# Gated long-convolution block with layer norms and a spiking squared-ReLU feed-forward

A Trainium2 kernel in raw Bass, and a series of changes to it. Each change is traced through the code, then its result is given.

The first phase walks 32 groups of 8 channels: the tensor engine projects keys, queries and values and convolves, while the vector engine multiplies each group by `vbuf` in `times_v` and into `qy` in `times_q`. The second phase walks 16 batch entries through output projection, layer norm, a squared-ReLU feed-forward, spike counts and a second layer norm. Most matmul operands are split into high and low fp16 halves, written by the scalar, pool and vector engines, and one `arena` is laid out again for the second phase. All order between engines comes from explicit semaphores, most of whose counts name a group, a batch entry or a tile.

## The inputs

The reference program's inputs, by name, type and shape:

~~~text
L0_attn_u: float32 [16, 512, 256]
L0_attn_Wq: float32 [256, 256]
L0_attn_bq: float32 [256]
L0_attn_Wk: float32 [256, 256]
L0_attn_bk: float32 [256]
L0_attn_Wv: float32 [256, 256]
L0_attn_bv: float32 [256]
L0_attn_k_kernel: float32 [256, 512]
L0_attn_k_D: float32 [256]
L0_attn_ssm_kernel: float32 [256, 512]
L0_attn_D: float32 [256]
L0_attn_Wo: float32 [256, 256]
L0_attn_bo: float32 [256]
L0_ffn_W_fc: float32 [1024, 256]
L0_ffn_W_proj: float32 [256, 1024]
~~~

## The kernel

This version passes the check below. Parts that the changes do not touch are left out, as marked.

~~~python
from contextlib import ExitStack
import concourse.bass as bass
from concourse import mybir
ALU = mybir.AluOpType
ACT = mybir.ActivationFunctionType
F32 = mybir.dt.float32
F16 = mybir.dt.float16
BF16 = mybir.dt.bfloat16
I32 = mybir.dt.int32
AX = mybir.AxisListType
P = 128
B, L, D, F = 16, 512, 256, 1024
NI = L // P
DT = D // P
FT = F // P
TOK = B * L
COL = NI * B
CH = 32
NC = D // CH
G = 8
GPC = CH // G
NG = D // G
HG = G // 2
HP = P // 2
QP = P // 4
ROWS = P + D * 2 * L
NCOPY = 16
SLICE = G * 2 * L
AHEAD = 8
NKP = 2 * AHEAD
NU = 8
UP = TOK // NU
BOTH = 4
PIECES = 2
EPS = 1e-5
X1S = 2.0 ** 10
cW, cK1, cK2, cF, cP, cH, cLK, cLV, cBK, cBV, cL1 = range(11)
NST = 11
# ... lines 39 to 60 left out
def build(nc, uT, u, wcat, wk_n, wv_n, bias, bo, k1, k2, kd1, kd2, woT, wfT, wpT, out):
    theta = spike_thresholds()
    STAIRS = 2 * len(theta)
    w16_dram = nc.dram_tensor("w16_dram", [P, NC, 2, DT * 3 * CH], F16, kind="Internal").ap()
    ksplit_dram = nc.dram_tensor("ksplit_dram", [2, D * 2 * L], F16, kind="Internal").ap()
    kpad_dram = nc.dram_tensor("kpad_dram", [2, NCOPY, ROWS], F16, kind="Internal").ap()
    with ExitStack() as ctx:
        def sb(name, shape, dt):
            return ctx.enter_context(nc.sbuf_tensor(name, shape, dt))
        def sem(name):
            return ctx.enter_context(nc.semaphore(name))
        qy = sb("qy", [P, D * COL], F32)
        ident = sb("ident", [P, P], F32)
        ident16 = sb("ident16", [P, P], BF16)
        part_max = sb("part_max", [P, 16], F32)
        all_max = sb("all_max", [P, 16], F32)
        u_maxima = sb("u_maxima", [P, NU + 2], F32)
        u_max = sb("u_max", [P, 1], F32)
        data_max = sb("data_max", [P, 4], F32)
        w_scale = sb("w_scale", [P, 6], F32)
        w_unscale = sb("w_unscale", [P, 6], F32)
        d_scale = sb("d_scale", [P, 3], F32)
        d_unscale = sb("d_unscale", [P, 3], F32)
        relu_scale = sb("relu_scale", [P, 1], F32)
        scratch = sb("scratch", [P, 16], F32)
        read_factor = sb("read_factor", [P, 8], F32)
        stair_at = sb("stair_at", [P, 8], F32)
        cell = sb("cell", [P, 2], F32)
        eps = sb("eps", [P, NI], F32)
        half_neg = sb("half_neg", [P, NI], F32)
        KB = 256
        arena = sb("arena", [P, 628 * KB // 4], F32)
        at = [0]
        def part(kb, dt, pattern=None, **dims):
            a = arena[:, int(at[0]):int(at[0] + kb * KB)]
            at[0] += kb * KB
            if dt != F32:
                a = a.bitcast(dt)
            return a.rearrange(pattern, **dims) if pattern else a
# ... lines 100 to 111 left out
        T = part(8 * 8, F16, "p (k c a n) -> p k c a n", k=8, c=HG, a=2)
# ... lines 113 to 115 left out
        at[0] = t_at + 4 * 8 * KB
        k_st = part(8, F32, "p (c t n) -> p c t n", c=2, t=DT)
        ksplit = part(8, F16, "p (c t a n) -> p c t a n", c=2, t=DT, a=2)
        w_st = part(6, F32, "p (c x) -> p c x", c=NC)
        wn_st = part(4, F32, "p (c t n) -> p c t n", c=2, t=DT)
        kd_st = part(0.25, F32)[:, 0:2 * DT].rearrange("p (c t) -> p c t", c=2)
        at[0] = 0
        wf16 = part(8, F16, "p (a t n) -> p a t n", a=2, t=DT)
        wp16 = part(8, F16, "p (a t n) -> p a t n", a=2, t=FT)
        at[0] = 20 * KB
        stage_at = at[0]
        wf_st = part(8, F32, "p (t n) -> p t n", t=DT)
        wp_st = part(8, F32, "p (t n) -> p t n", t=FT)
        at[0] = stage_at
        h_square = part(8, F32, "p (r n) -> p r n", r=4)
        h16 = part(16, F16, "p (a f n) -> p a f n", a=2, f=FT)
        yT = part(4, F32, "p (t n) -> p t n", t=DT)
        wo = part(2, F32, "p (t n) -> p t n", t=DT)
        bo_b = part(1, F32)
        sum1 = part(4, F32, "p (i n) -> p i n", i=NI)
        u_bo = part(8, F32, "p (r i n) -> p r i n", r=2, i=NI)
# ... lines 137 to 148 left out
        ps = ctx.enter_context(nc.psum_tensor("ps", [P, 8, 512], F32))
        PA = ps[:, 0:4, :]
        PAS = (PA, ps[:, 4:8, :])
        PC1 = ps[:, 4:6, :]
        PC2 = ps[:, 6:8, :]
        PT = ps[:, 0:2, :]
        PW = ps[:, 2:4, :]
        PN = PW.rearrange("p a (i n) -> p (a i) n", n=D)
        PH = ps[:, 4:6, :]
        PD = ps[:, 6:8, :]
        ld_k, ld_w, ld_b, ld_wf, ld_wp, ld_wo = (sem(n) for n in ("ld_k", "ld_w", "ld_b", "ld_wf", "ld_wp", "ld_wo"))
        ld_u = [sem(f"ld_u{n}") for n in range(NU)]
        id_zero, id_done, part_max_done, all_max_done = (
            sem(n) for n in ("id_zero", "id_done", "part_max_done", "all_max_done"))
        u_maxima_done, u_max_done, scales1, scale_u, scales2 = (
            sem(n) for n in ("u_maxima_done", "u_max_done", "scales1", "scale_u", "scales2"))
        part_max2_done, all_max2_done, scales3 = (sem(n) for n in ("part_max2_done", "all_max2_done", "scales3"))
        vlink = sem("vlink")
        w_scaled, w_hi, w_lo, f_hi, f_lo = (sem(n) for n in ("w_scaled", "w_hi", "w_lo", "f_hi", "f_lo"))
        u_hi, u_lo, u_scaled, u_lo_pool = (sem(n) for n in ("u_hi", "u_lo", "u_scaled", "u_lo_pool"))
        kpad_zero, kpad_hi, kpad_lo, kpad_head, ksplit_out, w16_out = (
            sem(n) for n in ("kpad_zero", "kpad_hi", "kpad_lo", "kpad_head", "ksplit_out", "w16_out"))
        kpad_out = [sem(f"kpad_out{n}") for n in range(NKP)]
        t_in = [sem(f"t_in{n}") for n in range(4)]
        t2_in = [sem(f"t2_in{n}") for n in range(4)]
        t2_zero = sem("t2_zero")
        t_zero, c1_masked, c2_masked, c2_copied = (
            sem(n) for n in ("t_zero", "c1_masked", "c2_masked", "c2_copied"))
        c1_copied = [sem(f"c1_copied{n}") for n in range(2)]
        c1_half, c2_half, c2_widened, causal_done = (
            sem(n) for n in ("c1_half", "c2_half", "c2_widened", "causal_done"))
        ld_wcur, ld_wnext, wcur_ready = (sem(n) for n in ("ld_wcur", "ld_wnext", "wcur_ready"))
        proj, proj_read, k_hi, k_lo = (sem(n) for n in ("proj", "proj_read", "k_hi", "k_lo"))
        kv_ready, kv_hi, kv_lo, y_ready = (sem(n) for n in ("kv_ready", "kv_hi", "kv_lo", "y_ready"))
        ld_u_seq = [sem(f"ld_u_seq{n}") for n in range(2)]
        u_bo_ready, y_seq_ready, y_turned, yT_ready, wo_done = (
            sem(n) for n in ("u_bo_ready", "y_seq_ready", "y_turned", "yT_ready", "wo_done"))
        sum1_ready, moments1_ready, root1_ready, shift1_ready, x1_ready = (
            sem(n) for n in ("sum1_ready", "moments1_ready", "root1_ready", "shift1_ready", "x1_ready"))
        sum2_ready, moments2_ready, root2_ready, shift2_ready, out_ready = (
            sem(n) for n in ("sum2_ready", "moments2_ready", "root2_ready", "shift2_ready", "out_ready"))
        moments = [sem(f"moments{n}") for n in range(2)]
        var_eps_ready = [sem(f"var_eps_ready{n}") for n in range(2)]
        x_turned, x_hi, x_lo, up_done, relu_ready = (
            sem(n) for n in ("x_turned", "x_hi", "x_lo", "up_done", "relu_ready"))
        square_ready, h_hi, h_lo, down_done, stair, counts_turned = (
# ... lines 195 to 197 left out
        GC = G * COL
        u_st = qy[:, :].rearrange("p (t n) -> p t n", t=DT)
        y_by_token = qy[:, :].rearrange("p (d i b) -> p i d b", d=D, i=NI)
        POOL_PIECES = (5, 7)
        def quarter_of(a, quarter):
            return a.rearrange("p (m b) -> p m b", b=B)[:, :, 4 * quarter:4 * quarter + 4]
        def dense(a):
            return a.rearrange("p (m b) -> p m b", b=4)
        def group_in(buf, s):
            nth = s % GPC
            return buf[:, :, nth] if s % PAIR < GPC else buf[:, nth]
        def keys_of(s):
            return group_in(kbuf, s).rearrange("p q (m b) -> p q m b", b=4)
        def by_quarter(a):
            return a.rearrange("p (m q b) -> p q m b", q=GPC, b=4)
        def windows1_of(s, half):
            return T[:, s % 2 * 2 + half]
        def windows2_of(s, half):
            return T[:, 4 + s % 2 * 2 + half].rearrange("p (t c) a n -> p t (c a) n", t=2)
        def shifted(windows):
            t = windows.rearrange("p c a n -> p (c a) n")
            return t[HP:P, :, HP:L], t[0:HP, :, 0:L - HP]
        def widened(windows, n):
            return windows[n:2 * n, :, :, n:L], windows[0:n, :, :, 0:L - n]
        PAIR = 2 * GPC
        def phase1(eng, step):
            with eng.Fori(0, NC // 2 - 1) as pair:
                for s in range(PAIR):
                    step(s, pair * PAIR, True)
            last = (NC // 2 - 1) * PAIR
            for s in range(PAIR):
                step(s, last, s < GPC)
        @block.sync
        def _(sp):
# ... lines 232 to 239 left out
            def spread(g):
                at, n = g * SLICE, SLICE // 16
                for conv in range(2):
                    src = ksplit_dram[conv, at:at + SLICE].rearrange("(r n) -> r n", n=n)
                    dst = kpad_dram[conv, :, P + at:P + at + SLICE].rearrange("k (r n) -> r k n", n=n)
                    sp.dma_start(dst, src.unsqueeze(1).to_broadcast([16, NCOPY, n])).then_inc(kpad_out[g % NKP], 16)
# ... lines 246 to 262 left out
            def load_w(chunk, dst, done):
                sp.dma_start(dst.rearrange("p a t x -> p (a t x)"),
                             w16_dram[:, chunk:chunk + 1].rearrange("p c a x -> p (c a x)")).then_inc(done, 16)
            sp.wait_ge(w16_out, 16)
            load_w(0, wcur, ld_wcur)
            load_w(1, wnext, ld_wnext)
            sp.wait_ge(kpad_zero, 1)
            sp.dma_start(kpad_dram[:, :, 0:P].rearrange("c k n -> (c k) n"), zeros[0:2 * NCOPY, :]).then_inc(kpad_head, 16)
            sp.wait_ge(ksplit_out, 32)
            for g in range(3):
                spread(g)
            sp.wait_ge(kpad_head, 16)
            for conv, g in ((0, 0), (0, 1), (1, 0)):
                for half in range(2):
# ... lines 277 to 279 left out
            def load_windows2(g, half):
                if g >= 2:
                    sp.wait_ge(c2_half, 2 * (g - 2) + half + 1)
                load_windows(1, half, g)
            for half in range(2):
                load_windows2(1, half)
            for s in range(NG):
                chunk = s // GPC + 2
                if s % GPC == 0 and chunk < NC:
                    sp.wait_ge(wcur_ready, 2 * (chunk - 1))
                    load_w(chunk, wnext, ld_wnext)
                if s + AHEAD < NG:
                    spread(s + AHEAD)
                if s + 2 < NG:
                    for half in range(2):
                        sp.wait_ge(c1_half, 2 * s + half + 1)
                        load_windows(0, half, s + 2)
                if 0 < s < NG - 1:
                    for half in range(2):
                        load_windows2(s + 1, half)
                if s == NG - 3:
                    sp.dma_start(wf_st, wfT.rearrange("(t p) n -> p t n", p=P)).then_inc(ld_wf, 16)
                if s == NG - 2:
                    sp.dma_start(wp_st, wpT.rearrange("(t p) n -> p t n", p=P)).then_inc(ld_wp, 16)
            sp.dma_start(wo, woT.rearrange("(t p) n -> p t n", p=P)).then_inc(ld_wo, 16)
            sp.dma_start(bo_b[:, 0:D], bo.partition_broadcast(P)).then_inc(ld_wo, 16)
            sp.wait_ge(c2_half, 2 * (NG - 1))
            def load_u(b, r):
                sp.dma_start(u_bo[:, r], u[bass.ds(b * NI, NI)].rearrange("i p n -> p i n")).then_inc(ld_u_seq[r], 16)
            def store(b, r):
                sp.wait_ge(out_ready, b + 1)
                sp.dma_start(out[bass.ds(b * NI, NI)].rearrange("i p n -> p i n"), out_buf[:, r]).then_inc(stored[r], 16)
            def next_u(b, r):
                sp.wait_ge(sum1_ready, b - 1)
                load_u(b, r)
            load_u(0, 0)
# ... lines 316 to 327 left out
            for r in range(2):
                sp.wait_ge(stored[r], 16 * (B // 2))
        @block.scalar
        def _(act):
# ... lines 332 to 335 left out
            def as_pairs(dst, src):
                return dst.bitcast(F32), src.bitcast(F32)
            act.wait_ge(id_done, 2)
            nc.scalar.activation(*as_pairs(causal, step_st), ACT.Copy).then_inc(causal_done, 1)
            act.wait_ge(scales1, 1)
            nc.scalar.activation(w_st, w_st, ACT.Copy, scale=w_scale[:, cW:cW + 1]).then_inc(w_scaled, 1)
            act.wait_ge(w_scaled, 1)
            nc.scalar.activation(w16[:, :, 0], w_st, ACT.Copy).then_inc(w_hi, 1)
            for c in range(2):
                nc.scalar.activation(k_st[:, c], k_st[:, c], ACT.Copy,
                                     scale=w_scale[:, cK1 + c:cK1 + c + 1]).then_inc(w_scaled, 1)
            for c in range(2):
                act.wait_ge(w_scaled, c + 2)
                nc.scalar.activation(ksplit[:, c, :, 0], k_st[:, c], ACT.Copy).then_inc(kpad_hi, 1)
            act.wait_ge(w_lo, 1)
            act.wait_ge(w_hi, 1)
# ... lines 352 to 367 left out
            def k_part(g):
                act.wait_ge(proj_read, GPC * (g // GPC + 1))
                if g >= 1:
                    act.wait_ge(c1_half, 2 * (g - 1) + 2)
                nc.scalar.activation(by_quarter(k16[:, 0]), keys_of(g), ACT.Copy).then_inc(k_hi, 1)
            def copy_windows(s, g, half):
                act.wait_ge(c1_masked, 2 * g + half + 1)
                nc.scalar.activation(*as_pairs(*shifted(windows1_of(s, half))), ACT.Copy).then_inc(c1_copied[half], 1)
            def copy_windows2(g, half):
                act.wait_ge(c2_widened, 2 * g + half + 1)
                nc.scalar.activation(*as_pairs(*widened(windows2_of(g, half), HP)), ACT.Copy).then_inc(c2_copied, 1)
# ... lines 379 to 396 left out
            def y_turn(i):
                act.wait_ge(y_turned, i + 1)
                nc.scalar.activation(yT, PT, ACT.Copy).then_inc(yT_ready, 1)
            def norm(half, i, r):
                src, dst = (sum1, x1[:, r]) if half == 0 else (x2, out_buf[:, r])
                act.wait_ge((shift1_ready, shift2_ready)[half], i + 1)
                for j in range(NI):
                    last = nc.scalar.activation(dst[:, j], src[:, j], ACT.Identity, bias=neg_mean[:, half, j:j + 1],
                                                scale=inv_root[:, half, j:j + 1])
                last.then_inc((x1_ready, out_ready)[half], 1)
            def x_turn(i, r):
                act.wait_ge(x_turned, i + 1)
                nc.scalar.activation(x16[:, r, 0], PT, ACT.Copy, scale=X1S).then_inc(x_hi, 1)
            def hidden_relu(i, f):
                act.wait_ge(up_done, i * FT + f + 1)
                if not isinstance(i, int) or i >= 1:
                    act.wait_ge(square_ready, i * FT + f - FT + 1)
                nc.scalar.activation(relu_h[:, f], PH[:, f % 2], ACT.Relu, scale=read_factor[:, 4:5]).then_inc(relu_ready, 1)
            def hidden_hi(i, f):
                act.wait_ge(square_ready, i * FT + f + 1)
                nc.scalar.activation(h16[:, 0, f], h_square[:, f % 4], ACT.Copy).then_inc(h_hi, 1)
            HI_LAG = 3
            def body(i, r, left, turn=None):
                first = isinstance(i, int) and i == 0
                if not first:
                    act.wait_ge(down_done, i * 2)
                for f in range(FT + HI_LAG):
                    if f < FT:
                        hidden_relu(i, f)
                    if f >= HI_LAG:
                        hidden_hi(i, f - HI_LAG)
                if left > 1:
                    y_turn(i + 2)
                if left:
                    if not first:
                        act.wait_ge(sum2_ready, i)
                    norm(0, i + 1, 1 - r)
                    x_turn(i + 1, 1 - r)
                if not first:
                    if turn is not None:
                        act.wait_ge(stored[1 - r], 16 * turn)
                    norm(1, i - 1, 1 - r)
            act.wait_ge(y_ready, NG)
            nc.scalar.activation(y_seq[:, 0], y_by_token[:, :, :, 0], ACT.Copy).then_inc(y_seq_ready, 1)
            y_turn(0)
            act.wait_ge(scales3, 1)
            nc.scalar.activation(wf16[:, 0], wf_st, ACT.Copy, scale=w_scale[:, cF:cF + 1]).then_inc(f_hi, 1)
            nc.scalar.activation(wp16[:, 0], wp_st, ACT.Copy, scale=w_scale[:, cP:cP + 1]).then_inc(f_hi, 1)
            y_turn(1)
            norm(0, 0, 0)
            x_turn(0, 0)
            body(0, 0, 2)
            body(1, 1, 2)
# ... lines 450 to 459 left out
        def _(pool):
# ... lines 461 to 464 left out
            nc.gpsimd.memset(eps[:, :], EPS).then_inc(id_zero, 1)
            pool.wait_ge(id_zero, 4)
            nc.gpsimd.affine_select(out=ident[:, :], in_=ident[:, :], compare_op=ALU.not_equal, fill=1.0,
                                    base=0, pattern=[[-1, P]], channel_multiplier=1).then_inc(id_done, 1)
            nc.gpsimd.affine_select(out=step_st, in_=step_st, compare_op=ALU.is_ge, fill=0.0,
                                    base=0, pattern=[[1, P]], channel_multiplier=-1).then_inc(id_done, 1)
            pool.wait_ge(id_done, 1)
            nc.gpsimd.tensor_copy(ident16[:, :], ident[:, :]).then_inc(id_done, 1)
            pool.wait_ge(part_max_done, 1)
            nc.gpsimd.partition_all_reduce(all_max[:, 0:NST], part_max[:, 0:NST], P, bass.bass_isa.ReduceOp.max
                                           ).then_inc(all_max_done, 1)
            pool.wait_ge(w_hi, 1)
            nc.gpsimd.tensor_tensor(w16[:, :, 1], w_st, w16[:, :, 0], ALU.subtract).then_inc(w_lo, 1)
            for c in range(2):
                pool.wait_ge(kpad_hi, c + 1)
                nc.gpsimd.tensor_tensor(ksplit[:, c, :, 1], k_st[:, c], ksplit[:, c, :, 0], ALU.subtract
                                        ).then_inc(kpad_lo, 1)
            pool.wait_ge(u_maxima_done, 1)
            nc.gpsimd.partition_all_reduce(u_max[:, :], u_maxima[:, NU:NU + 1], P, bass.bass_isa.ReduceOp.max
                                           ).then_inc(u_max_done, 1)
            def k_part(s, g):
                pool.wait_ge(k_hi, g + 1)
                nc.gpsimd.tensor_tensor(by_quarter(k16[:, 1]), keys_of(s), by_quarter(k16[:, 0]),
                                        ALU.subtract).then_inc(k_lo, 1)
            def step(s, base, more):
                pool.wait_ge(kv_hi, base + s + 1)
                nc.gpsimd.tensor_tensor(kv16[:, s % 2, 1], kv, kv16[:, s % 2, 0], ALU.subtract).then_inc(kv_lo, 1)
                if not (isinstance(base, int) and base + s == NG - 1):
                    k_part(s + 1, base + s + 1)
            def split_u(n):
                pool.wait_ge(u_hi, n + 1)
                cols = slice(n * UP, (n + 1) * UP)
                nc.gpsimd.tensor_tensor(u16[:, 1, :, cols], u_st[:, :, cols], u16[:, 0, :, cols], ALU.subtract
                                        ).then_inc(u_lo_pool, 1)
# ... lines 499 to 501 left out
            phase1(pool, step)
            pool.wait_ge(part_max2_done, 1)
            nc.gpsimd.partition_all_reduce(all_max[:, cF:cF + 3], part_max[:, cF:cF + 3], P, bass.bass_isa.ReduceOp.max
                                           ).then_inc(all_max2_done, 1)
            def gather(i, r):
                if not isinstance(i, int) or i >= 2:
                    pool.wait_ge(y_turned, i - 1)
                nc.gpsimd.tensor_copy(y_seq[:, r], y_by_token[:, :, :, bass.ds(i, 1)].rearrange("p i d b -> p i (d b)")
                                      ).then_inc(y_seq_ready, 1)
            def add_bo(i, r, nth):
                pool.wait_ge(ld_u_seq[r], 16 * nth)
                nc.gpsimd.tensor_tensor(u_bo[:, r], u_bo[:, r],
                                        bo_b[:, 0:D].unsqueeze(1).to_broadcast([P, NI, D]), ALU.add
                                        ).then_inc(u_bo_ready, 1)
            def h_part(i, f):
                pool.wait_ge(h_hi, i * FT + f + 1)
                nc.gpsimd.tensor_tensor(h16[:, 1, f], h_square[:, f % 4], h16[:, 0, f], ALU.subtract).then_inc(h_lo, 1)
            def root(half, i):
                pool.wait_ge((moments1_ready, moments2_ready)[half], i + 1)
                nc.gpsimd.tensor_tensor(var_eps[:, half], mean_var[:, half, :, 1], eps[:, :], ALU.add
                                        ).then_inc(var_eps_ready[half], 1)
                pool.wait_ge(var_eps_ready[half], i + 1)
                nc.gpsimd.tensor_tensor(inv_root[:, half], var_eps[:, half], half_neg[:, :], ALU.pow
                                        ).then_inc((root1_ready, root2_ready)[half], 1)
            pool.wait_ge(ld_wo, 32)
            add_bo(0, 0, 1)
            pool.wait_ge(y_ready, NG)
            pool.wait_ge(y_seq_ready, 1)
            gather(1, 1)
            root(0, 0)
            add_bo(1, 1, 1)
            gather(2, 0)
            def body(i, r, nth, left, first=False):
                if left:
                    root(0, i + 1)
                for f in range(FT):
                    h_part(i, f)
                if not first:
                    root(1, i - 1)
                if left > 1:
                    add_bo(i + 2, r, nth)
                if left > 2:
                    gather(i + 3, 1 - r)
# ... lines 545 to 553 left out
        def _(pe):
            def project(quarter, n, banks=PA, before=0):
                if not isinstance(n, int) or n > before:
                    pe.wait_ge(proj_read, n - before)
                for b in range(4 * quarter, 4 * quarter + 4):
                    for i in range(NI):
# ... lines 560 to 562 left out
                        for t in range(DT):
                            for x, w in ((0, 0), (0, 1), (1, 0)):
# ... lines 565 to 567 left out
                                k += 1
                last.then_inc(proj, 1)
            def convolve(half, out, data, taps, done):
                for c in range(HG):
# ... lines 572 to 590 left out
            def conv1(s, g):
                pe.wait_ge(k_lo, g + 1)
                if not isinstance(g, int) or g >= 2:
                    pe.wait_ge(kv_ready, g - 1)
                for half in range(2):
                    pe.wait_ge(c1_copied[half], g + 1)
                    convolve(half, PC1[:, s % 2], k16, lambda c, a: windows1_of(s, half)[:, c, a], c1_half)
# ... lines 598 to 605 left out
            def step(g):
# ... lines 607 to 610 left out
                if g == 0:
                    pe.wait_ge(proj_read, GPC)
                conv1(g, g)
                if g:
# ... lines 615 to 632 left out
            FIRST = GPC
# ... lines 634 to 636 left out
                pair_of_steps(nth)
            conv2(NG - 1, NG - 1)
            def turn(src, done):
                for i in range(NI):
                    for t in range(DT):
                        last = nc.tensor.transpose(PT[:, t, i * P:(i + 1) * P], src[:, i, t * P:(t + 1) * P],
                                                   ident[:, :])
                last.then_inc(done, 1)
            def turn_y(i, r):
                pe.wait_ge(y_seq_ready, i + 1)
                if not isinstance(i, int) or i >= 2:
                    pe.wait_ge(x_lo, i - 1)
                    pe.wait_ge(x_hi, i - 1)
                turn(y_seq[:, r], y_turned)
            def project_out(i):
                pe.wait_ge(yT_ready, i + 1)
                if not isinstance(i, int) or i >= 1:
                    pe.wait_ge(sum1_ready, i)
                if not isinstance(i, int) or i >= 3:
                    pe.wait_ge(sum2_ready, i - 2)
                for j in range(NI):
                    for t in range(DT):
                        last = nc.tensor.matmul(PW[:, j // 2, (j % 2) * D:(j % 2 + 1) * D], yT[:, t, j * P:(j + 1) * P],
                                                wo[:, t], start=(t == 0), stop=(t == DT - 1))
                last.then_inc(wo_done, 1)
            def turn_x(i, r, y_before=True):
                pe.wait_ge(x1_ready, i + 1)
                if y_before:
                    pe.wait_ge(yT_ready, i + 2)
                turn(x1[:, r], x_turned)
            def up(i, r, parts):
                pe.wait_ge(x_hi, i + 1)
                pe.wait_ge(x_lo, i + 1)
                for f in parts:
                    if not (isinstance(i, int) and i == 0 and f < 2):
                        pe.wait_ge(relu_ready, i * FT + f - 1)
                    k = 0
                    for t in range(DT):
                        for w, x in ((0, 0), (0, 1), (1, 0)):
                            last = nc.tensor.matmul(PH[:, f % 2], wf16[:, w, t, f * P:(f + 1) * P], x16[:, r, x, t],
                                                    start=(k == 0), stop=(k == 3 * DT - 1))
                            k += 1
                    last.then_inc(up_done, 1)
            def down_part(t, f, h, w, first, last):
                return nc.tensor.matmul(PD[:, t], wp16[:, w, f, t * P:(t + 1) * P], h16[:, h, f], start=first, stop=last)
            def down_first(i):
                if not isinstance(i, int) or i >= 1:
                    pe.wait_ge(stair, i * STAIRS)
                for f in range(FT):
                    pe.wait_ge(h_hi, i * FT + f + 1)
                    for t in range(DT if f < BOTH else 1):
                        for w in range(2):
                            down_part(t, f, 0, w, f == 0 and w == 0, False)
                for f in range(FT):
                    pe.wait_ge(h_lo, i * FT + f + 1)
                    last = down_part(0, f, 1, 0, False, f == FT - 1)
                last.then_inc(down_done, 1)
            def down_second(part):
                for f in range(BOTH, FT) if part == 0 else range(FT):
                    for h, w in ((0, 0), (0, 1)) if part == 0 else ((1, 0),):
                        last = down_part(1, f, h, w, False, f == FT - 1 and h == 1)
                if part:
                    last.then_inc(down_done, 1)
            def turn_counts(i, left):
                pe.wait_ge(stair, i * STAIRS + STAIRS)
                if left:
                    pe.wait_ge(sum1_ready, i + 3)
                for j in range(NI):
                    for t in range(DT):
                        last = nc.tensor.matmul(PN[:, j, t * P:(t + 1) * P], spike_count[:, t * L + j * P:t * L + (j + 1) * P],
                                                ident16[:, :], start=True, stop=True)
                last.then_inc(counts_turned, 1)
            def body(i, r, left):
                if left:
                    project_out(i + 1)
                up(i, r, range(0, 4))
                if not (isinstance(i, int) and i == 0):
                    turn_counts(i - 1, left)
                up(i, r, range(4, FT))
                if left > 1:
                    turn_y(i + 2, r)
                down_first(i)
                down_second(0)
                if left:
                    turn_x(i + 1, 1 - r, left > 1)
                down_second(1)
            pe.wait_ge(id_done, 3)
            turn_y(0, 0)
            pe.wait_ge(ld_wo, 32)
            project_out(0)
            turn_y(1, 1)
            turn_x(0, 0)
            pe.wait_ge(f_lo, 2)
            pe.wait_ge(f_hi, 2)
            body(0, 0, 2)
            with pe.Fori(0, B // 2 - 2) as pair:
                body(pair * 2 + 1, 1, 2)
                body(pair * 2 + 2, 0, 2)
            body(B - 3, 1, 2)
            body(B - 2, 0, 1)
            body(B - 1, 1, 0)
            turn_counts(B - 1, 0)
        @block.vector
        def _(dve):
            links = [0]
            def link(ins):
                links[0] += 1
                ins.then_inc(vlink, 1)
                dve.wait_ge(vlink, links[0])
# ... lines 746 to 758 left out
            def max_abs(dst, src, axis=AX.XY):
                link(nc.vector.tensor_reduce(dst, src, axis, ALU.max, apply_absolute_value=True))
            def max_of_row_sums(col, src, n):
                link(nc.vector.tensor_reduce(scratch[:, 0:n], src, AX.X, ALU.add, apply_absolute_value=True))
                max_abs(part_max[:, col:col + 1], scratch[:, 0:n], AX.X)
# ... lines 764 to 804 left out
            def split_u(n):
                dve.wait_ge(u_hi, n + 1)
                cols = slice(n * UP, (n + 1) * UP)
                nc.vector.scalar_tensor_tensor(u16[:, 1, :, cols], u_st[:, :, cols], d_scale[:, 0:1], u16[:, 0, :, cols],
                                               ALU.mult, ALU.subtract).then_inc(u_lo, 1)
            def tiles_of(banks, s):
                return banks.rearrange("p i (b x) -> p x (i b)", b=4)[:, s * CH:(s + 1) * CH]
            def bias_of(chunk, s):
                b = bias_b[:, bass.ds(chunk, 1), s].rearrange("p c d -> p (c d)")
                return b.to_broadcast([P, CH, NI * 4])
# ... lines 815 to 824 left out
            def read_keys_queries(quarter, r, n, chunk, banks=PA):
                dve.wait_ge(proj, n + 1)
                read_scaled(0, kbuf, quarter, r, chunk, banks)
                dst = quarter_of(qy[:, bass.ds(chunk * CH * COL, CH * COL)], quarter)
                nc.vector.tensor_tensor(dst.rearrange("p (d i) b -> p d i b", i=NI),
                                        tiles_of(banks, 2).rearrange("p d (i b) -> p d i b", b=4),
                                        bias_of(chunk, 2).rearrange("p d (i b) -> p d i b", b=4), ALU.add)
            def read_values(quarter, r, chunk, banks=PA):
                read_scaled(1, vbuf, quarter, r, chunk, banks).then_inc(proj_read, 1)
                if quarter == GPC - 1 and chunk + 1 < NC:
                    dve.wait_ge(ld_wnext, 16 * (chunk + 1))
                    nc.vector.tensor_copy(wcur, wnext).then_inc(wcur_ready, 2)
            def read_projection(quarter, r, n, chunk, banks=PA):
                read_keys_queries(quarter, r, n, chunk, banks)
                read_values(quarter, r, chunk, banks)
# ... lines 840 to 859 left out
            def windows2(g):
                if g == 0:
                    dve.wait_ge(t2_zero, 2)
                def widen(half):
                    dve.wait_ge(c2_masked, 2 * g + half + 1)
                    nc.vector.tensor_copy(*widened(windows2_of(g, half), QP)).then_inc(c2_widened, 1)
                for half in range(2):
                    mask(1, g, g, half)
                for half in range(2):
                    widen(half)
# ... lines 870 to 889 left out
            def times_v(s, g, n):
                dve.wait_ge(c1_half, 2 * g + 2)
                dve.wait_ge(proj_read, n)
                if not isinstance(g, int) or g >= 1:
                    dve.wait_ge(kv_lo, g)
                nc.vector.tensor_tensor(by_quarter(kv), by_quarter(PC1[:, s % 2]),
                                        group_in(vbuf, s).rearrange("p q (m b) -> p q m b", b=4), ALU.mult
                                        ).then_inc(kv_ready, 1)
            def times_q(s, g):
                dve.wait_ge(c2_half, 2 * g + 2)
                q = qy[:, bass.ds(g * GC, GC)]
                nc.vector.scalar_tensor_tensor(q, PC2[:, s % 2], read_factor[:, 3:4], q, ALU.mult, ALU.mult
                                               ).then_inc(y_ready, 1)
            def step(s, base, more, chunk, first=False):
                g = base + s
                if more:
                    dve.wait_ge(k_lo, g + 1)
                    read_keys_queries(s % GPC, (s // GPC + 1) % 2, g + GPC, chunk + s // GPC + 1)
                times_v(s, g, base + (s // GPC + 1) * GPC)
                if more:
                    dve.wait_ge(kv_ready, g + 1)
                    read_values(s % GPC, (s // GPC + 1) % 2, chunk + s // GPC + 1)
                if g:
                    times_q((s - 1) % PAIR, g - 1)
                windows2(g)
                if g + 2 < NG:
                    windows1((s + 2) % PAIR, g + 2)
            for s in range(PAIR):
                step(s, 0, True, 0, True)
            for pair in range(1, NC // 2 - 1):
                for s in range(PAIR):
                    step(s, pair * PAIR, True, pair * 2)
            for s in range(PAIR):
                step(s, NG - PAIR, s < GPC, NC - 2)
                if s == PAIR - 2:
                    dve.wait_ge(ld_wf, 16)
                    max_abs(part_max[:, cF:cF + 1], wf_st)
            dve.wait_ge(ld_wp, 16)
            max_abs(part_max[:, cP:cP + 1], wp_st)
            nc.vector.tensor_scalar(part_max[:, cH:cH + 1], part_max[:, cF:cF + 1], part_max[:, cF:cF + 1], D * D * 1.001,
                                    ALU.mult, ALU.mult).then_inc(part_max2_done, 1)
            times_q(PAIR - 1, NG - 1)
            dve.wait_ge(all_max2_done, 1)
            pow2(w_scale[:, 3:6], w_unscale[:, 3:6], all_max[:, 3:6], scratch[:, 0:3])
            b32 = relu_scale[:, :].bitcast(I32)
            link(nc.vector.tensor_scalar(b32, w_scale[:, cH:cH + 1].bitcast(I32), 1, None, ALU.logical_shift_right))
            link(nc.vector.tensor_scalar(b32, b32, float(127 << 22), None, ALU.add))
            link(nc.vector.tensor_scalar(b32, b32, 0x7F800000, None, ALU.bitwise_and))
            link(nc.vector.tensor_scalar(read_factor[:, 4:5], relu_scale[:, :], w_unscale[:, cF:cF + 1], 1.0 / X1S, ALU.mult, ALU.mult))
            link(nc.vector.tensor_scalar(scratch[:, 0:1], relu_scale[:, :], relu_scale[:, :], w_scale[:, cP:cP + 1], ALU.mult, ALU.mult))
            for n, edge in enumerate(theta):
                last = nc.vector.tensor_scalar(stair_at[:, n:n + 1], scratch[:, 0:1], edge, None, ALU.mult)
            last.then_inc(scales3, 1)
            dve.wait_ge(f_hi, 1)
            nc.vector.scalar_tensor_tensor(wf16[:, 1], wf_st, w_scale[:, cF:cF + 1], wf16[:, 0],
                                           ALU.mult, ALU.subtract).then_inc(f_lo, 1)
            dve.wait_ge(f_hi, 2)
            nc.vector.scalar_tensor_tensor(wp16[:, 1], wp_st, w_scale[:, cP:cP + 1], wp16[:, 0],
                                           ALU.mult, ALU.subtract).then_inc(f_lo, 1)
            def norm_factors(half, i, src):
                dve.wait_ge((sum1_ready, sum2_ready)[half], i + 1)
                for j in range(NI):
                    last = nc.vector.bn_stats(bn_parts[:, half, j], src[:, j])
                last.then_inc(moments[half], 1)
                dve.wait_ge(moments[half], i + 1)
                nc.vector.memset(cell[:, half:half + 1], 0.0)
                for j in range(NI):
                    last = nc.vector.bn_aggr(mean_var[:, half, j], bn_parts[:, half, j])
                last.then_inc((moments1_ready, moments2_ready)[half], 1)
            def norm_shift(half, i):
                dve.wait_ge((root1_ready, root2_ready)[half], i + 1)
                nc.vector.scalar_tensor_tensor(neg_mean[:, half], mean_var[:, half, :, 0], -1.0, inv_root[:, half], ALU.mult, ALU.mult
                                               ).then_inc((shift1_ready, shift2_ready)[half], 1)
            def first_sum(i, r):
                dve.wait_ge(wo_done, i + 1)
                dve.wait_ge(u_bo_ready, i + 1)
                if not isinstance(i, int) or i >= 1:
                    dve.wait_ge(x1_ready, i)
                nc.vector.tensor_tensor(sum1.rearrange("p i n -> p (i n)"), PW.rearrange("p a n -> p (a n)"),
                                        u_bo[:, r].rearrange("p i n -> p (i n)"), ALU.add).then_inc(sum1_ready, 1)
                norm_factors(0, i, sum1)
            def split_x(i, r):
                dve.wait_ge(x_hi, i + 1)
                nc.vector.scalar_tensor_tensor(x16[:, r, 1], PT, X1S, x16[:, r, 0], ALU.mult, ALU.subtract
                                               ).then_inc(x_lo, 1)
            def square(i, f):
                dve.wait_ge(relu_ready, i * FT + f + 1)
                if not (isinstance(i, int) and i == 0 and f < 4):
                    dve.wait_ge(h_lo, i * FT + f - 3)
                nc.vector.tensor_tensor(h_square[:, f % 4], relu_h[:, f], relu_h[:, f], ALU.mult).then_inc(square_ready, 1)
            def spikes(i, half, edges):
                dve.wait_ge(down_done, i * 2 + half + 1)
# ... lines 982 to 989 left out
            def second_sum(i, r, first):
                dve.wait_ge(counts_turned, i + 1)
                if not first:
                    dve.wait_ge(out_ready, i)
                nc.vector.scalar_tensor_tensor(x2.rearrange("p i n -> p (i n)"), PN.rearrange("p i n -> p (i n)"), 1.0 / len(theta),
                                               x1[:, r].rearrange("p i n -> p (i n)"), ALU.mult, ALU.add
                                               ).then_inc(sum2_ready, 1)
                norm_factors(1, i, x2)
            first_sum(0, 0)
            norm_shift(0, 0)
            split_x(0, 0)
            def body(i, r, first, last):
                if not last:
                    first_sum(i + 1, 1 - r)
                for f in range(FT):
                    square(i, f)
                    if f == 2 and not last:
                        norm_shift(0, i + 1)
                if not first:
                    second_sum(i - 1, 1 - r, isinstance(i, int) and i == 1)
                spikes(i, 0, range(0, len(theta)))
                if not first:
                    norm_shift(1, i - 1)
                if not last:
                    split_x(i + 1, 1 - r)
                spikes(i, 1, range(0, len(theta)))
# ... lines 1016 to 1024 left out
def kernel(**inputs):
# ... lines 1026 to 1041 left out
    for name, a in arrays.items():
        ins[f"in_{name}"] = np.ascontiguousarray(a)
        args.append(nc.dram_tensor(f"in_{name}", a.shape, mybir.dt.from_np(a.dtype), kind="ExternalInput").ap())
    args.append(nc.dram_tensor("out", (B * NI, P, D), F32, kind="ExternalOutput").ap())
# ... lines 1046 to 1049 left out
~~~

## The check

Each version is built for the chip and then run in the instruction-level simulator with its race detector on. The run must end, and the outputs must be finite and agree with the reference within bounds. A version can fail by a data race (a PSUM bank conflict among them), a semaphore race, a deadlock, NaN or inf, wrong values, a read of memory that it has not written, or a refusal by the build. The simulator fills memory that was never written with NaN and refuses most reads of bytes that still belong to an earlier tile.

## Change 1, to the kernel above

~~~diff
--- before.py
+++ after.py
@@ -682,6 +682,9 @@
             def down_first(i):
                 if not isinstance(i, int) or i >= 1:
                     pe.wait_ge(stair, i * STAIRS)
+                else:
+                    pe.wait_ge(f_lo, 2)
+                    pe.wait_ge(f_hi, 2)
                 for f in range(FT):
                     pe.wait_ge(h_hi, i * FT + f + 1)
                     for t in range(DT if f < BOTH else 1):
@@ -707,7 +710,7 @@
                                                 ident16[:, :], start=True, stop=True)
                 last.then_inc(counts_turned, 1)
             def body(i, r, left):
-                if left:
+                if left and not (isinstance(i, int) and i == 0):
                     project_out(i + 1)
                 up(i, r, range(0, 4))
                 if not (isinstance(i, int) and i == 0):
@@ -725,9 +728,10 @@
             pe.wait_ge(ld_wo, 32)
             project_out(0)
             turn_y(1, 1)
+            project_out(1)
             turn_x(0, 0)
-            pe.wait_ge(f_lo, 2)
-            pe.wait_ge(f_hi, 2)
+            pe.wait_ge(f_lo, 1)
+            pe.wait_ge(f_hi, 1)
             body(0, 0, 2)
             with pe.Fori(0, B // 2 - 2) as pair:
                 body(pair * 2 + 1, 1, 2)
~~~

The change issues `project_out(1)` ahead of `turn_x(0, 0)` instead of inside the first `body`, and moves the waits for the second `f_lo` and `f_hi` counts into `down_first(0)`. Two things are to be checked: whether `project_out(1)` overwrites `PW` only after `first_sum(0, 0)` has read it, and whether counts of 1 on `f_lo` and `f_hi` cover both halves of `wf16` that `up` reads.

`project_out(1)` is called with `i` = 1, so the tensor engine waits for `yT_ready` 2 and `sum1_ready` 1 before its matmuls write `PW`. The instruction in `first_sum(0, 0)` that reads `PW` is the one that carries `.then_inc(sum1_ready, 1)`. It needs `wo_done` 1 from `project_out(0)` and `u_bo_ready` 1, and `y_turn(1)` waits for `turn_y(1, 1)`; both tensor-engine calls are issued before `project_out(1)`, and no other printed wait in front of these instructions on the scalar, vector or pool queue needs `project_out(1)`. The overwrite follows the read without a circle, and `body(0, 0, 2)` skips its call, so `wo_done` still rises once per batch entry.

The scalar engine writes `wf16[:, 0]` and then `wp16[:, 0]`, each with one `f_hi`; the vector engine writes `wf16[:, 1]` and then `wp16[:, 1]`, each with one `f_lo`. The Trainium skill's PSUM page calls both queues strict FIFO, so counts of 1 mean both halves of `wf16`, all that `up` reads of the weights.

`wp16` is first read in `down_first(0)`, whose `else` branch waits for 2 and 2. `h16` covers `wp_st` only from `hidden_hi(0, 0)`, behind a `square_ready` issued after the `wp16` subtraction.

Verdict: it passes the check.

Result: the version passed the check.

## Change 2, to the kernel above

~~~diff
--- before.py
+++ after.py
@@ -924,6 +924,7 @@
                 if s == PAIR - 2:
                     dve.wait_ge(ld_wf, 16)
                     max_abs(part_max[:, cF:cF + 1], wf_st)
+            times_q(PAIR - 2, NG - 2)
             dve.wait_ge(ld_wp, 16)
             max_abs(part_max[:, cP:cP + 1], wp_st)
             nc.vector.tensor_scalar(part_max[:, cH:cH + 1], part_max[:, cF:cF + 1], part_max[:, cF:cF + 1], D * D * 1.001,
@@ -942,9 +943,6 @@
             last.then_inc(scales3, 1)
             dve.wait_ge(f_hi, 1)
             nc.vector.scalar_tensor_tensor(wf16[:, 1], wf_st, w_scale[:, cF:cF + 1], wf16[:, 0],
-                                           ALU.mult, ALU.subtract).then_inc(f_lo, 1)
-            dve.wait_ge(f_hi, 2)
-            nc.vector.scalar_tensor_tensor(wp16[:, 1], wp_st, w_scale[:, cP:cP + 1], wp16[:, 0],
                                            ALU.mult, ALU.subtract).then_inc(f_lo, 1)
             def norm_factors(half, i, src):
                 dve.wait_ge((sum1_ready, sum2_ready)[half], i + 1)
@@ -997,6 +995,9 @@
                 norm_factors(1, i, x2)
             first_sum(0, 0)
             norm_shift(0, 0)
+            dve.wait_ge(f_hi, 2)
+            nc.vector.scalar_tensor_tensor(wp16[:, 1], wp_st, w_scale[:, cP:cP + 1], wp16[:, 0],
+                                           ALU.mult, ALU.subtract).then_inc(f_lo, 1)
             split_x(0, 0)
             def body(i, r, first, last):
                 if not last:
~~~

The change adds a `times_q(PAIR - 2, NG - 2)` call after the last loop of steps and moves the `wp16` low-half subtraction behind `norm_shift(0, 0)`. Two things are to be checked: whether each group of `qy` is multiplied by its `PC2` result exactly once, with one `y_ready` increment per group, and whether the engines can reach the later `f_lo` increment with `wp_st` still intact.

In `step`, `if g:` runs `times_q((s - 1) % PAIR, g - 1)` for `g` = 1 to 31, which covers groups 0 to 30 and brings `y_ready` to 31. The added call is group 30 again and brings it to 32. The closing `times_q(PAIR - 1, NG - 1)` brings it to 33 for 32 groups.

The scalar engine passes `act.wait_ge(y_ready, NG)` at 32 and copies `y_by_token[:, :, :, 0]`, which spans all 256 channels of `qy`. Group 31, channels 248 to 255, is still to be written by the closing call, which waits only for `c2_half` 64. Nothing orders that write against the copy: a data race on `qy`. Group 30 is also multiplied twice, which spoils values, but outputs are compared only after the run ends, so the race is met first.

The later `f_lo` is reachable: `norm_shift(0, 0)` needs `project_out(0)` and the pool's `add_bo(0, 0, 1)` and `root(0, 0)`, none of which waits for the second `f_lo`, and `f_hi` 2 precedes `y_turn(1)`. `wp_st` lies under `h16[:, 0]`, first written after `up`, behind `pe.wait_ge(f_lo, 2)`.

Verdict: it fails with a data race.

Result: the version failed with a data race.

~~~text
RaceCondition: Single-core race (core 0)
WRITE(qy) without proper synchronization with prior op READ(qy) which is Activation instruction #212, but this WRITE is only synchronized with Activation instructions through #211.
Prior Instruction I-1008 : ACT Activation wait:S[y_ready]>=32 out=[dt.float32@arena_set+16128:[[40192, 128], [1, 1024]]] in=[dt.float32@qy_set:[[16384, 128], [16, 4], [64, 256]], 0, 1, 0] func=ActivationFunctionType.Copy  update:S[y_seq_ready]++1
[cut]
~~~

## Change 3, to the kernel above

~~~diff
--- before.py
+++ after.py
@@ -907,7 +907,6 @@
                     read_keys_queries(s % GPC, (s // GPC + 1) % 2, g + GPC, chunk + s // GPC + 1)
                 times_v(s, g, base + (s // GPC + 1) * GPC)
                 if more:
-                    dve.wait_ge(kv_ready, g + 1)
                     read_values(s % GPC, (s // GPC + 1) % 2, chunk + s // GPC + 1)
                 if g:
                     times_q((s - 1) % PAIR, g - 1)
~~~

The change removes the vector engine's wait on `kv_ready` between `times_v` and `read_values` in `step`. Two things are to be checked: whether the read of `vbuf` in `times_v` is ordered before `read_values` writes those bytes, and whether every engine that reads `kv` or overwrites `PC1` waits for `times_v` by a semaphore other than `proj_read`.

At `g` = 0, `times_v` reads `group_in(vbuf, 0)`, which is `vbuf[:, :, 0]` with the four quarters on the first axis. Next on the same queue, `read_values(0, 1, 1)` writes quarter 0 of chunk 1. Steps 4 to 7 read that chunk as `vbuf[:, nth]` with quarters on the second axis, so its quarter 0 belongs at `vbuf[:, nth, 0]` for four values of `nth`: exactly the bytes `times_v` reads.

The last waits before that write are `c1_half` 2 and `proj_read` 4 inside `times_v`. The four `proj_read` counts come from chunk 0's reads, all earlier than `times_v`. No wait names its completion now. The Trainium skill's VectorE page says that a Vector instruction that is not held can start before the earlier one has finished, so sharing a queue does not make the write wait until the read is done. The write of `vbuf` races with the read.

The other place holds: `conv1` waits for `kv_ready` `g - 1` before reusing `PC1[:, s % 2]`, the pool reads `kv` behind `kv_hi`, and `times_v` rewrites `kv` behind `kv_lo`. None leans on `proj_read`.

Verdict: it fails with a data race.

Result: the version failed with a data race.

~~~text
RaceCondition: Single-core race (core 0)
WRITE(arena) without proper synchronization with prior op READ(arena) which is DVE instruction #81, but this WRITE is only synchronized with DVE instructions through #71.
Prior Instruction I-5564 : DVE TensorTensor wait:S[proj_read]>=4 out=[dt.float32@arena_set+20480:[[40192, 128], [4, 4], [16, 32], [1, 4]]] in=[dt.float32@ps_set+2048:[[4096, 128], [4, 4], [16, 32], [1, 4]], dt.float32@arena_set+18432:[[40192, 128], [512, 4], [1, 128]]] op=AluOpType.mult  update:S[kv_ready]++1
[cut]
~~~
